# A change to a kernel

A Trainium2 kernel in raw Bass. Each change is traced through the code before it is run; then its result is given, and at the end why.

## The inputs

The reference program's inputs, by name, type and shape:

~~~text
L0_attn_hidden_states: float32 [8, 2048, 256]
L0_attn_in_proj_w: float32 [1024, 256]
L0_attn_conv1d_w: float32 [512, 4]
L0_attn_conv1d_b: float32 [512]
L0_attn_x_proj_w: float32 [48, 512]
L0_attn_dt_proj_w: float32 [512, 16]
L0_attn_dt_proj_b: float32 [512]
L0_attn_A_log: float32 [512, 16]
L0_attn_D_param: float32 [512]
L0_attn_out_proj_w: float32 [256, 512]
L0_ffn_gate_w: float32 [8, 256]
L0_ffn_ln_w: float32 [256]
L0_ffn_ln_b: float32 [256]
L0_ffn_fc1s: float32 [8, 1024, 256]
L0_ffn_b1s: float32 [8, 1024]
L0_ffn_fc2s: float32 [8, 256, 1024]
L0_ffn_b2s: float32 [8, 256]
~~~

## The kernel

This version passes the check below. Parts that the changes do not touch are left out, as marked.

~~~python
from contextlib import ExitStack
import concourse.bass as bass
from concourse import mybir
F32 = mybir.dt.float32
BF16 = mybir.dt.bfloat16
I32 = mybir.dt.int32
ALU = mybir.AluOpType
ACT = mybir.ActivationFunctionType
AX = mybir.AxisListType
P = 128
CH = 512
NB = CH // P
LN_EPS = 1e-5
class Alloc:
    def __init__(self, nc, ctx):
        self.nc, self.ctx = nc, ctx
    def sb(self, name, shape, dt=F32):
        return self.ctx.enter_context(self.nc.sbuf_tensor(name, shape, dt))
    def ps(self, name, shape, dt=F32):
        return self.ctx.enter_context(self.nc.psum_tensor(name, shape, dt))
    def sem(self, name):
        return self.ctx.enter_context(self.nc.semaphore(name))
STEPS = [(0, "X", 0), (0, "X", 1), (1, "X", 2), (1, "X", 3), (2, "Y", 0), (2, "C", 0),
         (3, "Y", 1), (3, "C", 1), (4, "Y", 2), (4, "C", 2), (5, "Y", 3), (5, "C", 3), (6, "T", 0), (6, "T", 1),
         (7, "XP", 0), (8, "CT", 0), (8, "D", 0), (9, "D", 1), (9, "D", 2), (10, "D", 3), (10, "L", 0),
         (11, "Z", 0), (11, "Z", 1), (12, "Z", 2), (12, "Z", 3), (13, "O", 0), (14, "O", 1)]
SPARE = 2
DA_RING, HT_RING = 4, 4
GROUP = {"X": "front", "C": "front", "XP": "front", "CT": "front", "D": "front", "Z": "front",
         "Y": "post1", "O": "post1", "T": "post2", "L": "post2"}
BANK = {(kind, i): n % SPARE for n, (_, kind, i) in enumerate(STEPS)}
ORDER = {g: [(k, i) for _, k, i in STEPS if GROUP[k] == g] for g in ("front", "post1", "post2")}
N_FRONT, N_POST1 = len(ORDER["front"]), len(ORDER["post1"])
LAG = {"front": -1, "post1": 1, "post2": 2}
DU = [("delta", 0), ("delta", 1), ("du", 0), ("delta", 2), ("du", 1), ("delta", 3), ("du", 2), ("du", 3)]
DU_AT = {14: (0, 1, 2, 3), 15: (4, 5, 6, 7)}
GATE_AT = 5
SILU_AT, SILU_Z_AT, SOFTPLUS_AT, DOUBLE_AT, ROUTER_EXP_AT = 7, 1, 12, 5, 13
NORM_AT, ROUTER_AT, ROUTER_END_AT, STATS_AT = 3, 11, 14, 15
def steps_of(groups):
    return [(slot, kind, i) for slot, kind, i in STEPS if GROUP[kind] in groups]
def last_use(m, ring):
    return next(k for k in range(1, 64) if (m - k) % 64 % ring == m % ring)
def nth(kind, i):
    return ORDER[GROUP[kind]].index((kind, i)) + 1
def stage1(nc, d, n_chunks, per_batch):
    DT, NS = 4, 16
    FR, P1, P2 = "front", "post1", "post2"
    BS = 4
    SM = 5
    assert per_batch % 4 == 0
    with ExitStack() as ctx:
        a = Alloc(nc, ctx)
        ident = a.sb("ident", [P, P])
        win = a.sb("win", [P, 2, 1024])
        wconv = a.sb("wconv", [P, DT, 4])
        conv = a.sb("conv", [P, DT, 4, P])
        wx = a.sb("wx", [P, DT, 48])
        wdt = a.sb("wdt", [16, 512])
        wo = a.sb("wo", [P, DT, 256])
        gate = a.sb("gate", [P, 2, 8])
        vecs = a.sb("vecs", [P, 3, DT])
        negA = a.sb("negA", [P, DT, NS])
        half = a.sb("half", [P, NB])
        keep_h = a.sb("keep_h", [P, 1], I32)
        keep_x = a.sb("keep_x", [P, 1], I32)
        xin = a.sb("xin", [P, 2, CH])
        xh = a.sb("xh", [P, DT, 3 + CH])
        u = [a.sb(f"u{i}", [P, DT, CH]) for i in range(2)]
        dl = [a.sb(f"dl{i}", [P, DT, CH]) for i in range(2)]
        du = [a.sb(f"du{i}", [P, DT, CH]) for i in range(2)]
        sz = [a.sb(f"sz{i}", [P, DT, CH]) for i in range(2)]
        xdbl = a.sb("xdbl", [48, CH])
        ct = [a.sb(f"ct{i}", [P, NB, NS]) for i in range(2)]
        bb = [a.sb(f"bb{i}", [P, BS, CH]) for i in range(2)]
        dbu = [a.sb(f"dbu{i}", [P, DT, CH]) for i in range(2)]
        h = [a.sb(f"h{i}", [P, DT, CH]) for i in range(2)]
        hlast = a.sb("hlast", [P, NS, DT])
        carry = a.sb("carry", [P, NS, DT])
        acc = [a.sb(f"acc{i}", [P, NB, 512]) for i in range(2)]
        g = a.sb("g", [P, DT, CH])
        xres = a.sb("xres", [P, NB, 256])
        stats = a.sb("stats", [P, NB, 6])
        mv = a.sb("mv", [P, NB, 2])
        ve = a.sb("ve", [P, NB])
        rstd = a.sb("rstd", [P, NB])
        shift = a.sb("shift", [P, NB])
        x2 = a.sb("x2", [P, NB, 256])
        x1t = x2[:].rearrange("p (i b) f -> p i (b f)", i=2)
        lg = a.sb("lg", [P, NB, 8])
        mx = a.sb("mx", [P, NB])
        ssum = a.sb("ssum", [P, NB])
        da = [(a.ps if i < 2 else a.sb)(f"da{i}", [P, CH]) for i in range(DA_RING)]
        ht = [a.ps(f"ht{i}", [P, 512]) for i in range(HT_RING)]
        spare = [a.ps(f"spare{i}", [P, 512]) for i in range(SPARE)]
        S = a.sem
        te_passed, dve_passed, sp_passed = S("te_passed"), S("dve_passed"), S("sp_passed")
        loaded, ident_ok = S("weights_loaded"), S("ident_ready")
        set_ok, negA_ok, conv_ok = S("constants_set"), S("negA_ready"), S("conv_ready")
        exp_done, dbu_done, scan_done, tr_done, mac_done = (
            S("exp_done"), S("dbu_done"), S("scan_done"), S("turned"), S("mac_done"))
        last_saved, carry_ok, halo_ok = S("last_saved"), S("carry_ready"), S("halo_ready")
        keep_h_ok, keep_x_ok = S("keep_h_toggled"), S("keep_x_toggled")
        pe = {FR: S("pe_front"), P1: S("pe_post1"), P2: S("pe_post2")}
        out_of = {FR: S("front_evacuated"), P1: S("post1_evacuated"), P2: S("post2_evacuated")}
        silu_u, silu_z, soft = S("silu_u"), S("silu_z"), S("softplus_steps")
        du_ok, gated, var_ok, rstd_ok = S("du_steps"), S("gated"), S("variance_ready"), S("rstd_ready")
        stats_ok, normed, doubled = S("stats_steps"), S("x1_ready"), S("x1_doubled")
        shift_ok = S("shift_ready")
        exp_l, sm = S("router_exp"), S("router_steps")
        xin_in, xres_in, b_out, b_in = (
            S("xin_in"), S("xres_in"), S("b_out"), [S(f"b_in{i}") for i in range(2)])
        x1_out, x2_out = S("x1_out"), S("x2_out")
        def step_done(kind, i, c):
            grp = GROUP[kind]
            k = c - LAG[grp]
            if kind == "L":
                return sm, k * SM + 2
            per = {FR: N_FRONT, P1: N_POST1, P2: 2}[grp]
            return out_of[grp], k * per + nth(kind, i)
        def pe_done(kind, i, c):
            grp = GROUP[kind]
            return pe[grp], (c - LAG[grp]) * len(ORDER[grp]) + nth(kind, i)
        with nc.Block() as block:
            @block.sync
            def _(sp):
                for dst, src in ((win, d["win"]), (wconv, d["wconv"]), (wx, d["wx"]), (wdt, d["wdt"]),
                                 (wo, d["wo"]), (gate, d["gate"]), (vecs, d["vecs"]), (negA, d["alog"])):
                    sp.dma_start(dst[:], src).then_inc(loaded, 16)
                def load_xin(f):
                    sp.dma_start(xin[:], d["xt"][:, bass.ds(f * CH, CH)].rearrange("(k p) t -> p k t", p=P)
                                 ).then_inc(xin_in, 16)
                def b_write(f, q):
                    s, v = step_done("XP", 0, f - 1)
                    sp.wait_ge(s, v)
                    sp.dma_start(d["b_rows"][q], xdbl[16:32, :]).then_inc(b_out, 16)
                def b_read(f, q, part):
                    if part == 0:
                        sp.wait_ge(b_out, 16 * f + 16)
                        sp.sem_inc(sp_passed, 1)
                    if not (isinstance(f, int) and f == 0 and part < 2):
                        sp.wait_ge(dbu_done, f * NS + (part - 1) * BS)
                    sp.dma_start(bb[part % 2][:], d["b_rows"][q, BS * part:BS * part + BS, :].partition_broadcast(P)
                                 ).then_inc(b_in[part % 2], 16)
                def chunk(c, q, groups, more, scan=True):
                    if scan:
                        b_read(c, q, 2)
                    if P2 in groups:
                        sp.wait_ge(normed, c - 1)
                        sp.dma_start(rows(d["x1s"], c - 2)[:, :, 0:256], xres[:]).then_inc(x1_out, 16)
                        sp.wait_ge(doubled, c - 1)
                        sp.dma_start(rows(d["acc"], c - 2), x2[:]).then_inc(x2_out, 16)
                    if P1 in groups:
                        if P2 in groups:
                            s, v = pe_done("T", 1, c)
                            sp.wait_ge(s, v)
                            sp.sem_inc(sp_passed, 1)
                            sp.wait_ge(x1_out, 16 * (c - 1))
                        sp.dma_start(xres[:], rows(d["x"], c - 1)).then_inc(xres_in, 16)
                    if scan:
                        b_read(c, q, 3)
                    if FR in groups:
                        b_write(c + 1, 1 - q)
                        b_read(c + 1, 1 - q, 0)
                        if more:
                            s, v = pe_done("Z", 3, c)
                            sp.wait_ge(s, v)
                            load_xin(c + 2)
                        b_read(c + 1, 1 - q, 1)
                def rows(t, c):
                    return t[bass.ds(c * CH, CH), :].rearrange("(b p) f -> p b f", p=P)
                load_xin(0)
                b_write(0, 0)
                b_read(0, 0, 0)
                b_read(0, 0, 1)
                s, v = pe_done("Z", 3, -1)
                sp.wait_ge(s, v)
                load_xin(1)
                chunk(0, 0, (FR,), True)
                chunk(1, 1, (FR, P1), True)
                with sp.Fori(1, n_chunks // 2 - 1) as j:
                    chunk(2 * j, 0, (FR, P1, P2), True)
                    chunk(2 * j + 1, 1, (FR, P1, P2), True)
                chunk(n_chunks - 2, 0, (FR, P1, P2), False)
                chunk(n_chunks - 1, 1, (P1, P2), False)
                chunk(n_chunks, 0, (P1, P2), False, False)
                chunk(n_chunks + 1, 1, (P2,), False, False)
                sp.wait_ge(x1_out, 16 * n_chunks)
                sp.wait_ge(x2_out, 16 * n_chunks)
            @block.gpsimd
            def _(pool):
                pool.memset(ident[:], 0.0).then_inc(ident_ok, 1)
                pool.memset(half[:], -0.5).then_inc(set_ok, 1)
                pool.memset(keep_h[:], -1).then_inc(keep_h_ok, 1)
                pool.memset(keep_x[:], -1).then_inc(keep_x_ok, 1)
                pool.wait_ge(ident_ok, 1)
                pool.affine_select(out=ident[:], in_=ident[:], compare_op=ALU.not_equal, fill=1.0, base=0,
                                   pattern=[[-1, P]], channel_multiplier=1).then_inc(ident_ok, 1)
                def delta_u(f, q, pieces):
                    for k in pieces:
                        what, dt = DU[k]
                        if k == 0:
                            pool.wait_ge(soft, 2 * f + 2)
                        if what == "delta":
                            pool.tensor_tensor(dl[q][:, dt, :], dl[q][:, dt, :], du[q][:, dt, :],
                                               ALU.add).then_inc(du_ok, 1)
                        else:
                            pool.wait_ge(du_ok, f * len(DU) + DU.index(("delta", dt)) + 1)
                            pool.tensor_tensor(du[q][:, dt, :], dl[q][:, dt, :], u[q][:, dt, :],
                                               ALU.mult).then_inc(du_ok, 1)
                def gating(c, q, i):
                    s, v = step_done("Y", i, c)
                    pool.wait_ge(s, v)
                    if i == 0:
                        pool.wait_ge(silu_z, c)
                    pool.tensor_tensor(g[:, i, :], g[:, i, :], sz[q][:, i, :], ALU.mult).then_inc(gated, 1)
                def chunk(c, q, groups, scan=True):
                    for n in range(NS if scan else 1):
                        if scan:
                            if n == 0:
                                pool.wait_ge(du_ok, (c + 1) * len(DU))
                            part, m = divmod(n, BS)
                            if m == 0:
                                pool.wait_ge(b_in[part % 2], 16 * (c * (NS // BS // 2) + part // 2) + 16)
                            if not (isinstance(c, int) and c == 0 and n < 2):
                                pool.wait_ge(scan_done, (c * NS + n - 1) * DT)
                            pool.tensor_tensor(dbu[n % 2][:], du[q][:],
                                               bb[part % 2][:, m:m + 1, :].to_broadcast([P, DT, CH]),
                                               ALU.mult).then_inc(dbu_done, 1)
                        if P2 in groups and n == (1 if scan else 0):
                            pool.wait_ge(var_ok, c - 1)
                            pool.tensor_tensor(rstd[:], ve[:], half[:], ALU.pow).then_inc(rstd_ok, 1)
                        if P1 in groups:
                            for i in range(DT):
                                if n == GATE_AT + i or not scan:
                                    gating(c, 1 - q, i)
                        if FR in groups and n in DU_AT:
                            delta_u(c + 1, 1 - q, DU_AT[n])
                chunk(0, 0, (FR,))
                chunk(1, 1, (FR, P1))
                with pool.Fori(1, n_chunks // 2 - 1) as j:
                    chunk(2 * j, 0, (FR, P1, P2))
                    chunk(2 * j + 1, 1, (FR, P1, P2))
                chunk(n_chunks - 2, 0, (FR, P1, P2))
                chunk(n_chunks - 1, 1, (P1, P2))
                chunk(n_chunks, 0, (P1, P2), False)
                chunk(n_chunks + 1, 1, (P2,), False)
            @block.scalar
            def _(act):
                act.wait_ge(loaded, 16 * 8)
                act.activation(negA[:], negA[:], ACT.Exp).then_inc(negA_ok, 1)
                act.wait_ge(negA_ok, 1)
                act.mul(negA[:], negA[:], -1.0).then_inc(negA_ok, 1)
                act.wait_ge(negA_ok, 2)
                def exps(c, q, n):
                    for dt in range(DT):
                        e = (c * NS + n) * DT + dt
                        if n == 0:
                            act.wait_ge(du_ok, c * len(DU) + DU.index(("delta", dt)) + 1)
                        m = n * DT + dt
                        if not (isinstance(c, int) and c == 0 and m < DA_RING):
                            act.wait_ge(scan_done, e - last_use(m, DA_RING) + 1)
                        act.activation(da[m % DA_RING][:], dl[q][:, dt, :], ACT.Exp,
                                       scale=negA[:, dt, n:n + 1]).then_inc(exp_done, 1)
                def save_last(c, n):
                    act.wait_ge(scan_done, (c * NS + n + 1) * DT)
                    act.copy(hlast[:, n, :], h[n % 2][:, :, CH - 1]).then_inc(last_saved, 1)
                def evacuate(kind, i, c, q):
                    bank = spare[BANK[kind, i]]
                    s, v = pe_done(kind, i, c)
                    act.wait_ge(s, v)
                    done = out_of[GROUP[kind]]
                    f = c + 1
                    if kind == "X":
                        if i == 0:
                            act.wait_ge(halo_ok, f + 1)
                        act.copy(xh[:, i, 3:], bank[:]).then_inc(done, 1)
                    elif kind == "C":
                        if not (isinstance(c, int) and c < 1):
                            s, v = step_done("Y", i, c)
                            act.wait_ge(s, v)
                        act.activation(u[q][:, i, :], bank[:], ACT.Identity,
                                       bias=vecs[:, 0, i:i + 1]).then_inc(done, 1)
                    elif kind == "Z":
                        if i == 0 and not (isinstance(c, int) and c < 1):
                            act.wait_ge(gated, DT * c)
                        act.copy(sz[q][:, i, :], bank[:]).then_inc(done, 1)
                    elif kind == "XP":
                        if not (isinstance(f, int) and f == 0):
                            act.wait_ge(b_out, 16 * f)
                        act.copy(xdbl[:], bank[0:48, :]).then_inc(done, 1)
                    elif kind == "CT":
                        act.copy(ct[q][:], bank[:, 0:NB * 48].rearrange("p (b r) -> p b r", b=NB)[:, :, 32:48]
                                 ).then_inc(done, 1)
                    elif kind == "D":
                        if not (isinstance(f, int) and f < 2):
                            act.wait_ge(dbu_done, (f - 1) * NS)
                        act.activation(dl[q][:, i, :], bank[:], ACT.Abs, bias=vecs[:, 1, i:i + 1])
                        act.activation(du[q][:, i, :], bank[:], ACT.Relu,
                                       bias=vecs[:, 1, i:i + 1]).then_inc(done, 1)
                    elif kind == "T":
                        if i == 0:
                            act.wait_ge(x2_out, 16 * (c - 1))
                        act.copy(x1t[:, i, :], bank[:]).then_inc(done, 1)
                def silu_of_u(f, q):
                    s, v = step_done("C", 3, f - 1)
                    act.wait_ge(s, v)
                    act.activation(u[q][:], u[q][:], ACT.Silu).then_inc(silu_u, 1)
                def silu_of_z(c, q):
                    s, v = step_done("Z", 3, c - 1)
                    act.wait_ge(s, v)
                    act.activation(sz[q][:], sz[q][:], ACT.Silu).then_inc(silu_z, 1)
                def softplus(f, q):
                    s, v = step_done("D", 3, f - 1)
                    act.wait_ge(s, v)
                    act.activation(dl[q][:], dl[q][:], ACT.Exp, scale=-1.0).then_inc(soft, 1)
                    act.wait_ge(soft, 2 * f + 1)
                    act.activation(dl[q][:], dl[q][:], ACT.Ln, bias=1.0).then_inc(soft, 1)
                def chunk(c, q, groups, scan=True):
                    todo = steps_of(groups)
                    for n in range(NS + 2):
                        if scan and n < NS:
                            exps(c, q, n)
                            if n > 0:
                                save_last(c, n - 1)
                        if n == 0 and not (isinstance(c, int) and c == 0) and (scan or P1 in groups and P2 in groups):
                            save_last(c - 1, NS - 1)
                        for slot, kind, i in todo:
                            if slot == n - 2 and kind not in ("Y", "O", "L"):
                                evacuate(kind, i, c, 1 - q)
                        if n == SILU_AT:
                            if FR in groups:
                                silu_of_u(c + 1, 1 - q)
                        if n == SILU_Z_AT and scan:
                            silu_of_z(c, q)
                        if n == SOFTPLUS_AT and FR in groups:
                            softplus(c + 1, 1 - q)
                        if n == NORM_AT + 1 and P2 in groups:
                            act.wait_ge(shift_ok, c - 1)
                            for b in range(NB):
                                last = act.activation(xres[:, b, :], xres[:, b, :], ACT.Identity,
                                                      bias=shift[:, b:b + 1], scale=rstd[:, b:b + 1])
                            last.then_inc(normed, 1)
                        if n == DOUBLE_AT and P2 in groups:
                            act.wait_ge(normed, c - 1)
                            act.mul(x2[:], xres[:], 2.0).then_inc(doubled, 1)
                        if n == ROUTER_EXP_AT and P2 in groups:
                            act.wait_ge(sm, (c - 2) * SM + 2)
                            act.activation(lg[:], lg[:], ACT.Exp).then_inc(exp_l, 1)
                for _, kind, i in steps_of((FR,)):
                    if (kind, i) == ("XP", 0):
                        silu_of_u(0, 0)
                    evacuate(kind, i, -1, 0)
                    if (kind, i) == ("D", 3):
                        softplus(0, 0)
                chunk(0, 0, (FR,))
                chunk(1, 1, (FR, P1))
                with act.Fori(1, n_chunks // 2 - 1) as j:
                    chunk(2 * j, 0, (FR, P1, P2))
                    chunk(2 * j + 1, 1, (FR, P1, P2))
                chunk(n_chunks - 2, 0, (FR, P1, P2))
                chunk(n_chunks - 1, 1, (P1, P2))
                chunk(n_chunks, 0, (P1, P2), False)
                chunk(n_chunks + 1, 1, (P2,), False)
            @block.tensor
            def _(te):
                te.wait_ge(loaded, 16 * 8)
                te.wait_ge(ident_ok, 2)
                te.wait_ge(conv_ok, 1)
                def step(kind, i, c, q, prev):
                    bank = spare[BANK[kind, i]]
                    if prev:
                        s, v = step_done(*prev)
                        te.wait_ge(s, v)
                    f, p = c + 1, c - 1
                    done = pe[GROUP[kind]]
                    if kind in ("X", "Z"):
                        if kind == "X" and i == 0:
                            te.wait_ge(xin_in, 16 * f + 16)
                        col = (512 if kind == "Z" else 0) + i * P
                        for k in range(2):
                            last = te.matmul(bank[:], win[:, k, col:col + P], xin[:, k, :],
                                             start=k == 0, stop=k == 1)
                    elif kind == "C":
                        s, v = step_done("X", i, c)
                        te.wait_ge(s, v)
                        for k in range(4):
                            last = te.matmul(bank[:], conv[:, i, k, :], xh[:, i, k:k + CH],
                                             start=k == 0, stop=k == 3)
                    elif kind == "XP":
                        te.wait_ge(silu_u, f + 1)
                        for k in range(DT):
                            last = te.matmul(bank[0:48, :], wx[:, k, :], u[q][:, k, :],
                                             start=k == 0, stop=k == DT - 1)
                    elif kind == "CT":
                        s, v = step_done("XP", 0, c)
                        te.wait_ge(s, v)
                        te.sem_inc(te_passed, 1)
                        for b in range(NB):
                            last = te.transpose(bank[:, b * 48:b * 48 + 48], xdbl[:, b * P:(b + 1) * P],
                                                ident[0:48, 0:48])
                    elif kind == "D":
                        last = te.matmul(bank[:], wdt[:, i * P:(i + 1) * P], xdbl[0:16, :],
                                         start=True, stop=True)
                    elif kind == "Y":
                        if i == 0:
                            te.wait_ge(mac_done, c * NS * NB)
                        for b in range(NB):
                            last = te.transpose(bank[:, b * P:(b + 1) * P], acc[q][:, b, i * P:(i + 1) * P],
                                                ident[:])
                    elif kind == "O":
                        if i == 0:
                            te.wait_ge(gated, DT * (p + 1))
                        for b in range(2):
                            for k in range(DT):
                                t0 = (2 * i + b) * P
                                last = te.matmul(bank[:, b * 256:(b + 1) * 256], g[:, k, t0:t0 + P], wo[:, k, :],
                                                 start=k == 0, stop=k == DT - 1)
                    elif kind == "T":
                        if i == 0:
                            te.wait_ge(normed, c - 1)
                        for b in range(2):
                            for k in range(2):
                                last = te.transpose(bank[:, (2 * b + k) * P:(2 * b + k + 1) * P],
                                                    xres[:, 2 * i + b, k * P:(k + 1) * P], ident[:])
                    elif kind == "L":
                        s, v = step_done("T", 1, c)
                        te.wait_ge(s, v)
                        for b in range(NB):
                            for k in range(2):
                                o = (2 * (b % 2) + k) * P
                                last = te.matmul(bank[:, b * 8:b * 8 + 8], x1t[:, b // 2, o:o + P], gate[:, k, :],
                                                 start=k == 0, stop=k == 1)
                    last.then_inc(done, 1)
                def turn(c, n, blocks):
                    for b in blocks:
                        m = n * NB + b
                        if b == 0:
                            te.wait_ge(scan_done, c * NS * DT + n * DT + DT)
                        if not (isinstance(c, int) and c == 0 and m < HT_RING):
                            te.wait_ge(mac_done, c * NS * NB + m - last_use(m, HT_RING) + 1)
                        for dt in range(DT):
                            last = te.transpose(ht[m % HT_RING][:, dt * P:(dt + 1) * P],
                                                h[n % 2][:, dt, b * P:(b + 1) * P], ident[:])
                        last.then_inc(tr_done, 1)
                def chunk(c, q, groups, before, scan=True):
                    todo, used = steps_of(groups), steps_of(before)
                    for n in range(NS):
                        if scan:
                            turn(c, n, range(HT_RING))
                        for k, (slot, kind, i) in enumerate(todo):
                            if slot != n:
                                continue
                            same = [(x, y, c) for _, x, y in todo[:k] if BANK[x, y] == BANK[kind, i]]
                            wrap = [(x, y, c - 1) for _, x, y in used if BANK[x, y] == BANK[kind, i]]
                            prev = (same or wrap or [None])[-1]
                            step(kind, i, c, 1 - q, prev)
                        if scan:
                            turn(c, n, range(HT_RING, NB))
                prev_of = {}
                for _, kind, i in steps_of((FR,)):
# ... lines 462 to 473 left out
            def _(dve):
# ... lines 475 to 482 left out
                for what, dt in DU:
                    if what == "delta":
                        dve.tensor_tensor(dl[0][:, dt, :], dl[0][:, dt, :], du[0][:, dt, :], ALU.add).then_inc(du_ok, 1)
                    else:
                        dve.wait_ge(du_ok, DU.index(("delta", dt)) + 1)
                        dve.tensor_tensor(du[0][:, dt, :], dl[0][:, dt, :], u[0][:, dt, :], ALU.mult).then_inc(du_ok, 1)
                def scans(c, q, n):
                    unit = c * NS + n
                    first = isinstance(c, int) and c == 0
                    dve.wait_ge(dbu_done, unit + 1)
                    if not (first and n < 2):
                        dve.wait_ge(tr_done, (unit - 1) * NB)
                        dve.wait_ge(last_saved, unit - 1)
                    for dt in range(DT):
                        dve.wait_ge(exp_done, unit * DT + dt + 1)
                        start = 0.0 if first else (carry if q == 0 else hlast)[:, n, dt:dt + 1]
                        dve.tensor_tensor_scan(h[n % 2][:, dt, :], da[(n * DT + dt) % DA_RING][:],
                                              dbu[n % 2][:, dt, :], start, ALU.mult, ALU.add).then_inc(scan_done, 1)
                def macs(c, q, n):
                    unit = c * NS + n
                    for b in range(NB):
                        dve.wait_ge(tr_done, unit * NB + b + 1)
                        cc = ct[q][:, b, n:n + 1]
                        if n == 0:
                            if b == 0:
                                s, v = step_done("CT", 0, c - 1)
                                dve.wait_ge(s, v)
                                if not (isinstance(c, int) and c < 2):
                                    dve.wait_ge(pe[P1], (c - 2) * N_POST1 + nth("Y", 3))
                            ins = dve.tensor_scalar(acc[q][:, b, :], ht[(n * NB + b) % HT_RING][:], cc, None, ALU.mult)
                        else:
                            dve.wait_ge(mac_done, (unit - 1) * NB + b + 1)
                            ins = dve.scalar_tensor_tensor(acc[q][:, b, :], ht[(n * NB + b) % HT_RING][:], cc, acc[q][:, b, :],
                                                          ALU.mult, ALU.add)
                        ins.then_inc(mac_done, 1)
                def post1_step(kind, i, c, q):
# ... lines 519 to 522 left out
                    if kind == "Y":
                        if i == 0 and not (isinstance(c, int) and c == 1):
                            dve.wait_ge(pe[P1], (p - 1) * N_POST1 + nth("O", 1))
                        dve.scalar_tensor_tensor(g[:, i, :], u[q][:, i, :], vecs[:, 2, i:i + 1], bank[:],
                                                ALU.mult, ALU.add).then_inc(out_of[P1], 1)
                    else:
                        if i == 0:
                            dve.wait_ge(xres_in, 16 * c)
                        x = xres[:, 2 * i:2 * i + 2, :].rearrange("p b f -> p (b f)")
                        dve.tensor_tensor(x, bank[:], x, ALU.add).then_inc(out_of[P1], 1)
                def layer_stats(c):
                    p = c - 1
                    s, v = step_done("O", 1, c)
                    dve.wait_ge(s, v)
                    if not (isinstance(c, int) and c == 1):
                        dve.wait_ge(rstd_ok, p)
                    for b in range(NB):
# ... lines 540 to 548 left out
                def layer_shift(c):
                    r = c - 2
                    dve.wait_ge(rstd_ok, r + 1)
                    dve.scalar_tensor_tensor(shift[:], mv[:, :, 0], -1.0, rstd[:], ALU.mult, ALU.mult
                                             ).then_inc(shift_ok, 1)
                def router(c, part):
                    r = c - 2
                    if part == 0:
# ... lines 557 to 562 left out
                        ins.then_inc(sm, 1)
                    else:
                        dve.wait_ge(exp_l, r + 1)
                        dve.reduce_sum(ssum[:], lg[:], AX.X).then_inc(sm, 1)
# ... lines 567 to 569 left out
                        dve.tensor_tensor(d["scores"][:, bass.ds(r * NB, NB), :], lg[:],
                                         ssum[:].unsqueeze(2).to_broadcast([P, NB, 8]), ALU.mult).then_inc(sm, 1)
                def chunk(c, q, groups, j, scan=True):
                    first = isinstance(c, int) and c == 0
                    todo = [(s, k, i) for s, k, i in steps_of(groups) if k in ("Y", "O")]
                    if scan and q == 0 and not first:
                        dve.wait_ge(last_saved, c * NS)
                        dve.wait_ge(keep_h_ok, j)
                        dve.tensor_scalar(carry[:].rearrange("p n d -> p (n d)").bitcast(I32),
                                         hlast[:].rearrange("p n d -> p (n d)").bitcast(I32),
                                         keep_h[:, 0:1], None, ALU.bitwise_and).then_inc(carry_ok, 1)
                        dve.wait_ge(carry_ok, j)
                        dve.tensor_scalar(keep_h[:], keep_h[:], -1, None, ALU.bitwise_xor).then_inc(keep_h_ok, 1)
                    for n in range(NS):
                        at = n - 1 if scan else n
                        summed = None
                        if scan and n > 0:
                            summed = (c, q, n - 1)
                        elif n == 0 and not first and (scan or P1 in groups and P2 in groups):
                            summed = (c - 1, 1 - q, NS - 1)
                        if scan:
                            scans(c, q, n)
                            if n == 0 and FR in groups:
                                halo(c + 1, 1 - q, j)
                        if summed:
                            macs(*summed)
                        for slot, kind, i in todo:
                            if slot == at and kind == "Y":
                                post1_step(kind, i, c, 1 - q)
                        for slot, kind, i in todo:
                            if slot == at and kind == "O":
                                post1_step(kind, i, c, 1 - q)
                        if P2 in groups and n == NORM_AT:
                            layer_shift(c)
                        if P2 in groups and n == ROUTER_AT:
                            router(c, 0)
                        if P2 in groups and n == ROUTER_END_AT:
                            router(c, 1)
                        if P1 in groups and n == STATS_AT:
                            layer_stats(c)
                def halo(f, q, j):
                    s, v = pe_done("C", 3, f - 2)
                    dve.wait_ge(s, v)
                    dst, src = xh[:, :, 0:3], xh[:, :, CH:CH + 3]
                    if q == 1:
                        dve.tensor_copy(dst, src).then_inc(halo_ok, 1)
                    else:
                        dve.wait_ge(keep_x_ok, j + 1)
                        dve.tensor_scalar(dst.bitcast(I32), src.bitcast(I32), keep_x[:, 0:1], None,
                                         ALU.bitwise_and).then_inc(halo_ok, 1)
                        dve.wait_ge(halo_ok, f + 1)
                        dve.tensor_scalar(keep_x[:], keep_x[:], -1, None, ALU.bitwise_xor).then_inc(keep_x_ok, 1)
# ... lines 622 to 631 left out
def stage2(nc, d, n_tok):
    E, G = 8, 16
    SL = n_tok // (G * P)
    J = SL * P
    K = n_tok // E
    BITS = 30
    with ExitStack() as ctx:
# ... lines 639 to 641 left out
        before = a.sb("groups_before", [P, P])
# ... lines 643 to 656 left out
        off = a.sb("off", [P, 1])
        big = [a.ps(f"big{i}", [P, 512]) for i in range(2)]
        tot = a.ps("tot", [P, 4])
        made, const_ok, mats = a.sem("masks_made"), a.sem("constants2"), a.sem("masks_ready")
        counted_take = a.sem("count_compared")
# ... lines 662 to 671 left out
            def _(sp):
                sp.dma_start(d["x1s"][:, 256:264].rearrange("(b p) e -> p b e", p=P), d["scores"]).then_inc(stored, 16)
                sp.wait_ge(stored, 16)
# ... lines 675 to 764 left out
def stage3(nc, d, n_tok):
    E, G = 8, 16
    SL = n_tok // (G * P)
    K = n_tok // E
    NT = K // P
    NG = NT // 4
    FM = 8
    HR = 4
    FR = mybir.dt.float32r
    assert NG == 4 and SL == 8
    with ExitStack() as ctx:
# ... lines 776 to 806 left out
        ot = [a.sb(f"ot{i}", [P, 4, 256]) for i in range(2)]
        tp = [a.ps(f"tp{i}", [P, 512]) for i in range(2)]
        f1 = [a.ps(f"f1_{i}", [P, 512]) for i in range(2)]
        f2 = [a.ps(f"f2_{i}", [P, 512]) for i in range(2)]
        lists = a.ps("lists", [P, 32])
        S = a.sem
        pool_passed, dve_passed = S("pool_passed3"), S("dve_passed3")
# ... lines 814 to 826 left out
        def rest_done(m, grp):
            who = "dve" if m in tiles_of["dve"] else "pool"
            return h_rest[who], grp * len(tiles_of[who]) + tiles_of[who].index(m) + 1
        def rest_of_hidden(eng, who, m, grp):
            eng.wait_ge(gelu_ok, grp * FM + m + 1)
            eng.tensor_tensor(hbl[:, m, :], hraw[:, m % HR, :], hbh[:, m, :].bitcast(F32),
                              ALU.subtract).then_inc(h_rest[who], 1)
        def flat(t):
            return t[:].rearrange("p k f -> p (k f)")
        with nc.Block() as block:
            def run(eng, prologue, step):
                prologue()
                for p in range(2):
                    for t in range(NG):
                        step(p, t, p, True, 2)
                with eng.Fori(1, E // 2 - 1) as j:
                    for p in range(2):
                        for t in range(NG):
                            step(2 * j + p, t, p, True, 2)
                for p in range(2):
                    for t in range(NG):
                        step(E - 2 + p, t, p, p == 0, min(2, NG - 1 - t) if p else 2)
            @block.sync
            def _(sp):
                sp.dma_start(ln[:], d["ln"]).then_inc(small_in, 16)
                sp.dma_start(b2[:].rearrange("p e f -> p (e f)"), d["b2"].partition_broadcast(P)).then_inc(small_in, 16)
                def load_weights(e, which):
                    if not (isinstance(e, int) and e == 0 and which == 0):
                        sp.wait_ge(w_rest, 2 * e + which)
                    src = d[("w1", "w2")[which]][bass.ds(e, 1)].rearrange("a p k f -> p (a k f)")
                    sp.dma_start(wraw[:], src).then_inc(w_in, 16)
                def load_bias(e, p):
                    sp.dma_start(b1[p][:], d["b1"][bass.ds(e, 1)].rearrange("a p k -> p (a k)")).then_inc(b1_in[p], 16)
                def prologue():
                    load_weights(0, 0)
                    load_bias(0, 0)
                    load_weights(0, 1)
                def step(e, t, p, following, ahead):
                    if not following:
                        return
                    if t == 0:
                        load_weights(e + 1, 0)
                        sp.wait_ge(f2_ok, e * NT + 4)
                        load_bias(e + 1, 1 - p)
                    if t == 1:
                        load_weights(e + 1, 1)
                run(sp, prologue, step)
            @block.gpsimd
            def _(pool):
# ... lines 876 to 883 left out
                def gather(e, t, p):
                    grp = e * NG + t
                    if t == 0:
                        pool.wait_ge(idx_ok, e + 1)
                    if not isinstance(e, int) or e > 0:
                        pool.wait_ge(ot_ok, grp - 3)
                    pool.sem_inc(pool_passed, 1)
                    for b in range(4):
                        pool.indirect_dma_start(
                            out=xg[t][:, b, :], out_offset=None, in_=d["x1s"],
                            in_offset=bass.IndirectOffsetOnAxis(ap=idx[p][:, 4 * t + b:4 * t + b + 1], axis=0),
                        ).then_inc(gathered[t], 16)
                def power(grp):
                    pool.wait_ge(var_ok, grp + 1)
                    pool.tensor_tensor(rstd[:], ve[:], half[:], ALU.pow).then_inc(rstd_ok, 1)
                def prologue():
                    gather(0, 0, 0)
                    gather(0, 1, 0)
                    power(0)
                def step(e, t, p, following, ahead):
# ... lines 904 to 908 left out
                    if ahead >= 2:
                        if t + 2 < NG:
                            gather(e, t + 2, p)
                        else:
                            gather(e + 1, t + 2 - NG, 1 - p)
                    pool.wait_ge(ot_ok, grp + 1)
# ... lines 915 to 927 left out
            def _(act):
                act.wait_ge(small_in, 32)
                def turn_out(grp):
                    for k in range(2):
                        act.wait_ge(tp_ok, 2 * grp + k + 1)
                        if not isinstance(grp, int) or grp > 0:
                            act.wait_ge(yt_rest, 2 * (grp - 1) + k + 1)
                        for out in (yt, yth):
                            last = act.activation(out[:, k, :], tp[k][:], ACT.Identity, bias=ln[:, 1, k:k + 1],
                                                  scale=ln[:, 0, k:k + 1])
                        last.then_inc(yt_ok, 1)
                def step(e, t, p, following, ahead):
# ... lines 940 to 942 left out
                    for m in range(FM):
                        act.wait_ge(f1_ok, grp * FM + m + 1)
                        if m == 0 and not (isinstance(e, int) and grp == 0):
                            act.wait_ge(f2_ok, grp * 4)
                        if m >= HR or not (isinstance(e, int) and grp == 0):
                            s, v = rest_done((m - HR) % FM, grp if m >= HR else grp - 1)
                            act.wait_ge(s, v)
                        for out in (hraw[:, m % HR, :], hbh[:, m, :]):
# ... lines 951 to 956 left out
            def _(te):
                te.wait_ge(ident_ok, 1)
                def token_list(e, slabs):
                    for s in slabs:
                        te.wait_ge(oh_ok, e * SL + s + 1)
                        if s == 0:
                            te.wait_ge(rhs_ok, 3 * e + 3)
                        for g in range(G):
                            last = te.matmul(lists[:], onehot[s % 2][:, g, :],
                                             rhs[:, s, g].rearrange("p a t -> p (a t)"),
                                             start=s == 0 and g == 0, stop=s == SL - 1 and g == G - 1)
                        last.then_inc(oh_used, 1)
                def turn(grp):
                    te.wait_ge(xn_ok, grp + 1)
                    for k in range(2):
                        if not isinstance(grp, int) or grp > 0:
                            te.wait_ge(yt_ok, 2 * (grp - 1) + k + 1)
                        for b in range(4):
                            last = te.transpose(tp[k][:, b * P:(b + 1) * P], xn[:, b, k * P:(k + 1) * P], ident[:])
                        last.then_inc(tp_ok, 1)
                def prologue():
                    token_list(0, range(SL))
                    turn(0)
                def step(e, t, p, following, ahead):
# ... lines 981 to 984 left out
                    for m in range(FM):
                        if m >= 2 or not (isinstance(e, int) and grp == 0):
                            te.wait_ge(gelu_ok, grp * FM + m - 1)
                        parts = [(w, y, k) for k in range(2) for w, y in (
# ... lines 989 to 997 left out
                    for b in range(4):
                        if not (isinstance(e, int) and grp == 0) and b % 2 == 0:
                            te.wait_ge(biased, 2 * (grp - 1) + b // 2 + 1)
                        rows = slice(b * P, (b + 1) * P)
# ... lines 1002 to 1018 left out
            def _(dve):
# ... lines 1020 to 1024 left out
                def list_rhs(e):
                    hi = d["hi"][:, :, bass.ds(e, 1), :].rearrange("p s a g -> p s (a g)")
                    if not (isinstance(e, int) and e == 0):
                        dve.wait_ge(oh_used, e * SL)
                        dve.wait_ge(rhs_ok, 3 * e)
                    dve.tensor_tensor(isin[:], hi.unsqueeze(3).to_broadcast([P, SL, G, 16]),
                                      count[:, 0:16].unsqueeze(1).unsqueeze(1).to_broadcast([P, SL, G, 16]),
                                      ALU.is_equal).then_inc(rhs_ok, 1)
                    dve.wait_ge(rhs_ok, 3 * e + 1)
                    dve.tensor_tensor(rhs[:, :, :, 0, :], isin[:], blk[:].unsqueeze(3).to_broadcast([P, SL, G, 16]),
                                      ALU.mult).then_inc(rhs_ok, 1)
                    dve.tensor_scalar(rhs[:, :, :, 1, :], isin[:], pid[:, 0:1], None, ALU.mult).then_inc(rhs_ok, 1)
                def list_onehot(e, s):
                    if not (isinstance(e, int) and e == 0 and s < 2):
                        dve.wait_ge(oh_used, e * SL + s - 1)
                    lo = d["lo"][:, s, bass.ds(e, 1), :].rearrange("p a g -> p (a g)")
                    dve.tensor_tensor(onehot[s % 2][:], lo.unsqueeze(2).to_broadcast([P, G, P]),
                                      count[:].unsqueeze(1).to_broadcast([P, G, P]), ALU.is_equal).then_inc(oh_ok, 1)
                def list_index(e, p):
                    dve.wait_ge(oh_used, (e + 1) * SL)
                    dve.tensor_copy(idxf[:], lists[:, 16:32]).then_inc(idxf_ok, 1)
                    dve.wait_ge(idxf_ok, e + 1)
                    if not isinstance(e, int) or e > 1:
                        for k in range(NG):
                            dve.wait_ge(added[k], 64 * (e - 1))
                    dve.scalar_tensor_tensor(idx[p][:], lists[:, 0:16], float(P), idxf[:], ALU.mult, ALU.add
                                             ).then_inc(idx_ok, 1)
                def row_stats(grp, e, r):
                    dve.wait_ge(gathered[r], 64 * (e + 1))
                    if not isinstance(grp, int) or grp > 0:
                        dve.wait_ge(rstd_ok, grp)
                    for b in range(4):
                        last = dve.bn_stats(stats[:, b, :], xg[r][:, b, 0:256])
                    last.then_inc(st, 1)
                def variance(grp):
                    dve.wait_ge(st, 2 * grp + 1)
                    dve.sem_inc(dve_passed, 1)
                    for b in range(4):
                        last = dve.bn_aggr(mv[:, b, :], stats[:, b, :])
                    last.then_inc(st, 1)
                    dve.wait_ge(st, 2 * grp + 2)
                    dve.tensor_scalar(ve[:], mv[:, :, 1], LN_EPS, None, ALU.add).then_inc(var_ok, 1)
                def normalise(grp, r):
                    if not isinstance(grp, int) or grp > 0:
                        dve.wait_ge(tp_ok, 2 * grp)
                    dve.wait_ge(rstd_ok, grp + 1)
                    for b in range(4):
                        last = dve.tensor_scalar(xn[:, b, :], xg[r][:, b, 0:256], mv[:, b, 0:1], rstd[:, b:b + 1],
                                                 ALU.subtract, ALU.mult)
                    last.then_inc(xn_ok, 1)
                def split_weights(e, p, which):
                    upper = flat((w1h, w2h)[which][p])
                    dve.wait_ge(w_in, 16 * (2 * e + which) + 16)
                    dve.tensor_copy(upper, wraw[:]).then_inc(w_upper, 1)
                    dve.wait_ge(w_upper, 2 * e + which + 1)
                    dve.tensor_tensor(flat((w1l, w2l)[which][p]), wraw[:], upper.bitcast(F32), ALU.subtract
                                      ).then_inc(w_rest, 1)
                def rest_of_input(grp):
                    for k in range(2):
                        dve.wait_ge(yt_ok, 2 * grp + k + 1)
                        dve.tensor_tensor(ytl[:, k, :], yt[:, k, :], yth[:, k, :].bitcast(F32), ALU.subtract
                                          ).then_inc(yt_rest, 1)
                def prologue():
                    list_rhs(0)
                    for s in range(SL):
                        if s in (3, 6):
                            split_weights(0, 0, s // 3 - 1)
                        list_onehot(0, s)
                    list_index(0, 0)
                    row_stats(0, 0, 0)
                    variance(0)
                    normalise(0, 0)
                    rest_of_input(0)
                def step(e, t, p, following, ahead):
# ... lines 1099 to 1118 left out
                    if ahead >= 1:
                        rest_of_input(grp + 1)
                    if not isinstance(e, int) or grp > 1:
                        dve.wait_ge(added[(t - 2) % NG], 64 * (e + (1 if t >= 2 else 0)))
                    for i in range(2):
                        dve.wait_ge(f2_ok, grp * 4 + 2 * i + 2)
# ... lines 1125 to 1132 left out
def stage4(nc, d, n_tok):
    R, NBUF = 4, 8
# ... lines 1135 to 1154 left out
            def _(sp):
                def load(i, b):
                    sp.dma_start(x[b][:], view[bass.ds(i, 1)].rearrange("a p r f -> p (a r) f")).then_inc(x_in[b], 16)
                for b in range(NBUF):
                    load(b, b)
                with sp.Fori(1, n // NBUF) as j:
                    for b in range(NBUF):
                        sp.wait_ge(x_out[b], 16 * j)
                        load(NBUF * j + b, b)
# ... lines 1164 to 1178 left out
            def _(pool):
                pool.memset(half[:], -0.5).then_inc(half_ok, 1)
                pool.wait_ge(half_ok, 1)
                with pool.Fori(0, n // NBUF) as j:
                    for b in range(NBUF):
                        pool.wait_ge(var_ok, NBUF * j + b + 1)
                        pool.tensor_tensor(rstd[b][:], ve[b][:], half[:], ALU.pow).then_inc(rstd_ok, 1)
            @block.vector
            def _(dve):
                def row_stats(i, j, b):
                    dve.wait_ge(x_in[b], 16 * (j + 1))
                    for r in range(R):
                        last = dve.bn_stats(stats[:, r, :], x[b][:, r, :])
                    last.then_inc(st, 1)
                    dve.wait_ge(st, 2 * i + 1)
                    dve.sem_inc(passed, 1)
                    for r in range(R):
                        last = dve.bn_aggr(mv[b][:, r, :], stats[:, r, :])
                    last.then_inc(st, 1)
                    dve.wait_ge(st, 2 * i + 2)
                    dve.tensor_scalar(ve[b][:], mv[b][:, :, 1], LN_EPS, None, ALU.add).then_inc(var_ok, 1)
                def norm(i, b):
                    dve.wait_ge(rstd_ok, i + 1)
                    dve.scalar_tensor_tensor(shift[b][:], mv[b][:, :, 0], -1.0, rstd[b][:], ALU.mult, ALU.mult
                                             ).then_inc(shift_ok, 1)
# ... lines 1204 to 1212 left out
def program(nc, d, n_tok, n_batch):
    with ExitStack() as ctx:
        a = Alloc(nc, ctx)
        d["scores"] = a.sb("scores", [P, n_tok // P, 8])[:]
        stage1(nc, d, n_tok // CH, n_tok // n_batch // CH)
        d["lo"] = a.sb("lo", [P, n_tok // (16 * P), 8, 16], BF16)[:]
        d["hi"] = a.sb("hi", [P, n_tok // (16 * P), 8, 16], BF16)[:]
        stage2(nc, d, n_tok)
        stage3(nc, d, n_tok)
        stage4(nc, d, n_tok)
def kernel(**inputs):
# ... lines 1224 to 1232 left out
    def tiles(w, n):
        return c(w.reshape((n, P) + w.shape[1:]).swapaxes(0, 1))
# ... lines 1235 to 1247 left out
    d = {k: nc.dram_tensor(f"in_{k}", v.shape, F32, kind="ExternalInput").ap() for k, v in arrays.items()}
    d["b_rows"] = nc.dram_tensor("b_rows", [2, 16, CH], F32).ap()
    d["x1s"] = nc.dram_tensor("x1_scores", [n_tok, 264], F32).ap()
    d["acc"] = nc.dram_tensor("sums", [n_tok, dm], F32).ap()
    d["out"] = nc.dram_tensor("out", [n_tok, dm], F32, kind="ExternalOutput").ap()
# ... lines 1253 to 1256 left out
~~~

## The check

Each version is built for the chip and then run in the instruction-level simulator with its race detector on. The run must end, and the outputs must be finite and agree with the reference within bounds. A version can fail by a data race, a semaphore race, a deadlock, NaN or inf, wrong values, a read of memory that it has not written, or a refusal by the build. The simulator fills memory that was never written with NaN and refuses most reads of bytes that still belong to an earlier tile.

## Change 1, to the kernel above

~~~diff
--- before.py
+++ after.py
@@ -25,7 +25,7 @@
          (7, "XP", 0), (8, "CT", 0), (8, "D", 0), (9, "D", 1), (9, "D", 2), (10, "D", 3), (10, "L", 0),
          (11, "Z", 0), (11, "Z", 1), (12, "Z", 2), (12, "Z", 3), (13, "O", 0), (14, "O", 1)]
 SPARE = 2
-DA_RING, HT_RING = 4, 4
+DA_RING, HT_RING = 2, 4
 GROUP = {"X": "front", "C": "front", "XP": "front", "CT": "front", "D": "front", "Z": "front",
          "Y": "post1", "O": "post1", "T": "post2", "L": "post2"}
 BANK = {(kind, i): n % SPARE for n, (_, kind, i) in enumerate(STEPS)}
@@ -90,7 +90,7 @@
         lg = a.sb("lg", [P, NB, 8])
         mx = a.sb("mx", [P, NB])
         ssum = a.sb("ssum", [P, NB])
-        da = [(a.ps if i < 2 else a.sb)(f"da{i}", [P, CH]) for i in range(DA_RING)]
+        da = [a.ps(f"da{i}", [P, CH]) for i in range(DA_RING)]
         ht = [a.ps(f"ht{i}", [P, 512]) for i in range(HT_RING)]
         spare = [a.ps(f"spare{i}", [P, 512]) for i in range(SPARE)]
         S = a.sem
@@ -319,12 +319,12 @@
                 def chunk(c, q, groups, scan=True):
                     todo = steps_of(groups)
                     for n in range(NS + 2):
+                        if n == 0 and not (isinstance(c, int) and c == 0) and (scan or P1 in groups and P2 in groups):
+                            save_last(c - 1, NS - 1)
                         if scan and n < NS:
                             exps(c, q, n)
                             if n > 0:
                                 save_last(c, n - 1)
-                        if n == 0 and not (isinstance(c, int) and c == 0) and (scan or P1 in groups and P2 in groups):
-                            save_last(c - 1, NS - 1)
                         for slot, kind, i in todo:
                             if slot == n - 2 and kind not in ("Y", "O", "L"):
                                 evacuate(kind, i, c, 1 - q)
~~~

### Trace

1. Hunks in order.
   - `DA_RING, HT_RING = 2, 4`: the decay ring drops from four buffers to two. This touches `da`, the indices `m % DA_RING` and `(n * DT + dt) % DA_RING`, and the `scan_done` threshold through `last_use`.
   - `da = [a.ps(...)]`: da0 and da1 stay in PSUM; SBUF da2 and da3 vanish.
   - ACT `chunk`: `save_last(c - 1, NS - 1)` moves ahead of `exps(c, q, 0)`. This touches `hlast`, `h[1]` and `last_saved`.

2. Space and legality. Each [P, 512] fp32 buffer is 2048 bytes, one bank. 2 da + 4 ht + 2 spare = 8 banks, as before. SBUF shrinks by 4096 bytes per partition. ScalarE may write fp32 PSUM and VectorE may read it; the scan has `da` as its one PSUM input, since `dbu` and the start value are in SBUF. No printed line names da2 or da3.

3. Does the reuse wait protect a slot? `last_use(m, 2)` is 2 for every m, including m=0, since (0-2)%64%2 = 0. The wait becomes `scan_done >= e - 1`, so scan e-2, the last reader of that slot, is complete. First trips: e=0 and 1 skip; e=2 waits for 1, e=3 for 2. Middle: c=2, n=0, dt=0 has e=128 and waits for 127, completing scan 126. Last unit n=15, dt=3 is m=63, slot 1, after m=61. The scan reads the same parity after `exp_done` reaches e+1. While ACT writes one slot, DVE reads the other bank.

4. Can exps at n=0 hang? dt=2 now needs scan (c,0,0). For q=0, DVE first has `dve.wait_ge(last_saved, c * NS)`, which needs the save of unit 15 of c-1. That save now stands before `exps(c, q, 0)`. It waits for `scan_done` at c*64, and all 64 exps of c-1 are already issued. For c=2: saves reach 32, the carry starts, scan 128 runs, and exp e=130 gets its `scan_done` 129. The moved line closes this.

5. Other units: scan (c,n) wants `last_saved >= unit - 1`. Before `exps(c,n)`, ACT has issued saves through n-2, exactly unit-1 in number. For n=1 the saves through c-1 give c*16, exactly unit-1. For c=0, n=0 and 1 skip this wait, and n=2 needs 1, issued in iteration 1.

6. Does the tighter coupling close a cycle through TE? Scan n needs `tr_done` (unit-1)*4, meaning turn(n-2), behind TE steps through slot n-3. Those need evacuations of earlier bank users, done by ACT by iteration n-1, before `exps(n)`.

7. DVE iteration n then runs macs(n-1), needing turn(n-1) behind slot n-2. Slot 9 (D1, D2) needs CT and D0 from ACT iteration 10; slot 12 needs Z0 and Z1 from iteration 13. Each fits, because ACT iteration n-1 needs only scans(n-1), which DVE issues before that iteration's macs.

8. Tightest same-iteration cases. Y0 in slot 2 uses bank 0 after X2, evacuated in ACT iteration 3; DVE handles Y0 in iteration 3 but after `scans(c, q, 3)`, so exps(3) can finish. L in slot 10 uses bank 0 after D2, evacuated in ACT iteration 11; router part 0 comes after scans(11). O0 in slot 13 needs Z2, evacuated in iteration 14, also after scans(14). Router and `post1_step` are partly left out.

9. Does Pool block a scan on later ACT work? dbu(15) sits behind `delta_u` at n=14, which needs softplus at ACT n=12; D3, slot 10, is evacuated just before it. Gating at n=5 needs Y0 from DVE iteration 3; gating 3 at n=8 needs Y3 from iteration 6. `rstd` at n=1 needs statistics from the previous chunk. ACT's normalise at n=4 needs the shift of DVE iteration 3; its router exp at 13 needs part 0 at 11. X0's evacuation at ACT 2 needs halo at DVE 0. None of these waits points forward.

10. Does the moved save race? It writes `hlast[:, 15, :]` after all scans of c-1, the reader of that column when q=1. Carry reads after `last_saved` c*16. It reads `h[1]`, next written by scan (c,1) under the same count. `last_saved` is still incremented only by ACT, in the same sequence.

11. Ends. `chunk(n_chunks, ..., False)` has P1 and P2, so it saves once and has no exps. `chunk(n_chunks + 1)` saves nothing. Every hlast column still gets one save per scanned chunk.

12. Weighing: no race, shape fault or cycle is found. The riskiest access is the exp into a bank used two scans earlier, closed by `act.wait_ge(scan_done, e - last_use(m, DA_RING) + 1)`; the chunk-boundary hang is closed by the moved save. The forecast is a pass.

Verdict before the run: it passes the check (chance of passing: 93 in 100).

### Result

The version passed the check. It also gave the right result on a Trainium2 chip.

## Why change 1 passed

A near version deadlocked:

~~~text
DeadlockException: Deadlock detected!
simulate(): machine quiescent with 7 timeline(s) still parked — deadlock:
  Core 0: DVE waits for ACT, ACT waits for DVE.
  The program has branches, so an instruction said to be still to come may never run.
  Core 0: DVE is stuck at I-6781 (EventSemaphore, just before kernel.py:578): last_saved (Sem113) is 31 and must be >= 32. ACT I-1394 (TensorCopy, kernel.py:267) would add 1, but comes 5 instructions after I-1377, where ACT is stuck; 64 more instructions would add to it.
[cut]
~~~

From that version to this one:

~~~diff
--- before.py
+++ after.py
@@ -320,10 +320,10 @@
                     todo = steps_of(groups)
                     for n in range(NS + 2):
+                        if n == 0 and not (isinstance(c, int) and c == 0) and (scan or P1 in groups and P2 in groups):
+                            save_last(c - 1, NS - 1)
                         if scan and n < NS:
                             exps(c, q, n)
                             if n > 0:
                                 save_last(c, n - 1)
-                        if n == 0 and not (isinstance(c, int) and c == 0) and (scan or P1 in groups and P2 in groups):
-                            save_last(c - 1, NS - 1)
                         for slot, kind, i in todo:
                             if slot == n - 2 and kind not in ("Y", "O", "L"):
~~~

The easiest place to break was the start of an even chunk. DVE does `dve.wait_ge(last_saved, c * NS)` before it forms `carry` and runs any scan of that chunk.

With two `da` buffers, `exps(c, q, 0)` cannot finish ahead of those scans. For c=2, exp 130 (dt=2) waits for `scan_done` at 130 - 2 + 1 = 129, which includes scan 128, the chunk's first. With four buffers even exp 131 waited only for 128, which chunk 1 supplies, so the old order worked there.

The near version issued `save_last(c - 1, NS - 1)` after those exps. Its message shows DVE with `last_saved` at 31, needing 32, and the ACT copy that would add one queued behind the instruction where ACT is stuck. That instruction's semaphore is not named; it is likely the `scan_done` wait of dt=2. Here the save is issued first and waits only for `scan_done` 128, whose exps are already issued.

The rule comes from the code's waits and each engine's program order; the message confirms the cycle. Buffer reuse stays safe through `act.wait_ge(scan_done, e - last_use(m, DA_RING) + 1)`: exp e follows scan e-2, the slot's last reader.

The trace in hindsight. The forecast was right, and by the real cause. Step 4 decided it: saves reach 32, the carry starts, scan 128 runs, and exp 130 gets its 129. The near version's 31 against 32 matches that count. Step 3 rightly closes slot reuse with a distance of two.

Step 7 is false where it says ACT iteration n-1 "needs only scans(n-1)". Iterations also wait on other engines: C0's evacuation in iteration 4 waits for `step_done("Y", i, c)`, supplied by DVE in iteration 3, and every evacuation waits for `pe_done`. Step 9 covers several such waits, but not this one, which also points backward. Step 6 is false where it says that the evacuations of earlier bank users are "done by ACT": Y, O and L are evacuated by DVE. Y1 in slot 3, for one, reuses the bank of Y0, which DVE frees in iteration 3, and Z1 in slot 11 reuses the bank of L, which router part 0 frees in iteration 11; both waits point backward too. Step 8 marks `post1_step` and `router` as partly left out; the pass settles that no cycle through them occurred in the run.

To carry over. When a ring between two engines shrinks, recompute its reuse waits at each chunk start, and check that any increment the consumer needs from the producer before its first item of the chunk is issued before the producer's first wait for an item of that chunk.
